# A change to a kernel

A Trainium2 kernel in raw Bass. Each change is traced through the code before it is run; then its result is given, and at the end why.

## The inputs

From the reference program:

~~~python
kernel_name = 'mk_flamingo_gated_d1_seqx_r4_f73c15'
~~~

The reference program's inputs, by name, type and shape:

~~~text
x: float32 [64, 128, 256]
ctx_768: float32 [64, 128, 192]
g_xattn: float32 [1]
g_ffn: float32 [1]
L0_xattn_wq: float32 [256, 256]
L0_xattn_bq: float32 [256]
L0_xattn_wk: float32 [192, 256]
L0_xattn_bk: float32 [256]
L0_xattn_wv: float32 [192, 256]
L0_xattn_bv: float32 [256]
L0_xattn_wo: float32 [256, 256]
L0_xattn_bo: float32 [256]
L0_ffn_router_w: float32 [32, 256]
L0_ffn_router_b: float32 [32]
L0_ffn_weights1: float32 [32, 256, 64]
L0_ffn_bias1: float32 [32, 64]
L0_ffn_weights2: float32 [32, 64, 256]
L0_ffn_bias2: float32 [32, 256]
~~~

## The kernel

This version passes the check below. Parts that the changes do not touch are left out, as marked.

~~~python
import concourse.bass as bass
from concourse import mybir
from concourse.alu_op_type import AluOpType as ALU
from contextlib import ExitStack
F32, F16, BF16 = mybir.dt.float32, mybir.dt.float16, mybir.dt.bfloat16
U32, I32 = mybir.dt.uint32, mybir.dt.int32
ACT = mybir.ActivationFunctionType
X = mybir.AxisListType.X
P = 128
BATCHES, D, DC = 64, 256, 192
HEADS, DH = 16, 16
E, H = 32, 64
GB = 4
GROUPS = BATCHES // GB
GT = GB * P
TOKENS = BATCHES * P
KT = D // P
HP = HEADS // 2
STACK = 3 * DH
# ... lines 20 to 23 left out
VW = DH + 2
WS = 8.0
# ... lines 26 to 38 left out
SLICE = E // GROUPS
class Group:
    def __init__(self, off):
        self.off = off
        self.par, self.tri = off % 2, off % 3
    def plus(self, d):
        return Group(self.off + d)
    def real(self):
        return 0 <= self.off < GROUPS
    def count(self, per, k=0):
        return self.off * per + k
    def halved(self, per, k=0):
        return (self.off // 2) * per + k
    def thirds(self, per, k=0):
        return (self.off // 3) * per + k
def wait(eng, sem, value):
    if isinstance(value, int) and value <= 0:
        return
    eng.wait_ge(sem, value)
def build(nc, x, ctx_t, g2, wq, bq, wk, bk, wv, bv, wo, bo, rw, rb, w1, b1, w2, b2, out):
    es = ExitStack()
    with es:
# ... lines 61 to 79 left out
        wq_s = sb("wq_s", [P, 2, KT, D], F16)
        wk_s = sb("wk_s", [P, 2, 2, D], F16)
        wv_s = sb("wv_s", [P, 2, 2, D], F16)
        wo_s = sb("wo_s", [P, 2, KT, D], F16)
        rw_s = sb("rw_s", [P, 2, KT, E], F16)
        rb_b = sb("rb_b", [P, E])
        bqk = sb("bqk", [P, 2, KT])
        bqk8 = sb("bqk8", [P, 2, KT])
        bvc = sb("bvc", [P, KT])
        gbias = sb("gbias", [P, D])
        gate = sb("gate", [P, 2])
        tg = sb("tg", [P, 2])
        b1c = sb("b1c", [P, E])
        b2hl = sb("b2hl", [E, 2, D], F16)
        w1s = sb("w1s", [P, 2, E * KT * P], F16)
        w2s = sb("w2s", [P, 2, E * D], F16)
        w1r = sb("w1r", [P, SLICE * KT * H])
        w2r = sb("w2r", [P, SLICE * D])
# ... lines 98 to 102 left out
        st1 = sb("st1", [P, GB, 6])
        mv1 = sb("mv1", [P, GB, 2])
# ... lines 105 to 128 left out
        wraw = xn2
        wraw2 = xres
        ot_flat = ot[:].rearrange("p a n -> p (a n)")
        bvb = ot_flat[:, 0:KT * P].rearrange("p (k n) -> p k n", k=KT)
        bo_b = ot_flat[:, 2 * P:2 * P + D]
        b2raw = ot_flat[0:E, 4 * P:4 * P + D]
        rw_raw = ot_flat[:, 6 * P:6 * P + KT * E].rearrange("p (k e) -> p k e", k=KT)
# ... lines 136 to 154 left out
        carry_v = sb("carry_v", [P, 4])
# ... lines 156 to 163 left out
        trow = w1r[0:1, 0:2 * P].bitcast(U32).rearrange("p (a b) -> p a b", a=2)
# ... lines 165 to 174 left out
        hs = ks[:].rearrange("p a k t -> p (a k t)")[:, 0:2 * P].rearrange("p (g t) -> p g t", g=2)
        S = [pb("S0"), pb("S1")]
# ... lines 177 to 183 stand in the diff
        s_ready s_max mt_ready m_done st_ready exp_done av_ready av_out o_ready nrm_r nrm_done at_ready
        at_hi at_lo xb_done y_ready x2_done ln2_st ln2_mv ln2_sm xn2_done x2t_ready x2t_hi x2t_lo
        lg_ready lg_done route hot_done rk_ready rk_read rk_link pos_done ids_done
        ew_r8 ew_hi ew_lo
        t_link p_rows t_cols t_tr t_rows
        f_norm f_t f_hi f_lo f_h f_hs f_hr f_hlo f_y f_yr f_out f_carry""".split()
        s_ = {n: sem(n) for n in names}
        x_in = [sem("x_in0"), sem("x_in1")]
        y_in = [sem("y_in0"), sem("y_in1")]
        xr_in = [sem("xr_in0"), sem("xr_in1")]
        ew_in = sem("ew_in")
# ... lines 195 to 216 left out
        def tiles_schedule(eng, fstep, lead, experts=(), scale=1):
            words, held = {}, {}
            def tiles(t):
                def get(d):
# ... lines 221 to 223 left out
                    if d in experts and j not in held:
                        held[j] = eng.snap(((words[j // PACK] >> (5 * (j % PACK))) & (E - 1)) * scale)
                    return (j, j % NG, j // NG, held.get(j))
                return get
            for t in range(-lead, TILES + 4):
                if experts and 0 <= t < TILES and t % PACK == 0:
                    words[t // PACK] = load_row(eng, 0, t // PACK, 1, E ** PACK - 1)[0]
# ... lines 231 to 238 stand in the diff
                wait(sp, s_["xn_done"], a.count(1))
                sp.dma_start(xin[:, :, :],
                             x[a.count(GB):a.count(GB, GB), :, :].rearrange("b p n -> p b n")).then_inc(x_in[a.par], 16)
                wait(sp, s_["y_hi"], a.count(3))
# ... lines 243 to 259 stand in the diff
                for t in range(KT):
                    sp.dma_start(kstk[64 * t + STACK:64 * t + STACK + 1, buf, :, :],
                                 ms_row[:].unsqueeze(1).to_broadcast([1, HP, GT])).then_inc(s_["row_in"], 16)
            sp.wait_ge(s_["row_in"], 16 * 6)
            def send_max(n1):
                if n1.real():
                    wait(sp, s_["m_done"], n1.count(1, 1))
                    for half in range(2):
                        sp.dma_start(qstk[64 * half + STACK:64 * half + STACK + 1, n1.tri, :, :],
                                     mrow[HP * half:HP * half + HP, :]).then_inc(m_in[n1.par], 16)
            def step(s):
                a, n1, g = s.plus(3), s.plus(1), s
                if s.off > -4:
                    load_x(s.plus(4))
                if a.real():
                    for t in range(KT):
                        wait(sp, s_["q_hi"], a.count(2, t + 1))
                        sp.dma_start(q_image[a.par, t, 1].rearrange("d j n -> j d n"), qs[:, 0, t, :]
                                     ).then_inc(q_out, 16)
                    for t in range(KT):
                        wait(sp, s_["q_lo"], a.count(2, t + 1))
                        sp.dma_start(q_image[a.par, t, 0].rearrange("d j n -> j d n"), qs[:, 1, t, :]
                                     ).then_inc(q_out, 16)
                    for t in range(KT):
                        wait(sp, s_["k_hi"], a.count(2, t + 1))
                        sp.dma_start(k_image[a.par, t, 0].rearrange("d j n -> j d n"), ks[:, 0, t, :]
                                     ).then_inc(k_out, 16)
                    for t in range(KT):
# ... lines 288 to 297 stand in the diff
                        for t in range(KT):
                            rows_of = 64 * t
# ... lines 300 to 305 left out
                    stack(qstk[:, a.tri, :, :], q_image[a.par], 1)
                    wait(sp, k_out, a.count(64, 64))
                    stack(kstk[:, a.tri, :, :], k_image[a.par], 0)
                if n1.real():
# ... lines 310 to 315 stand in the diff
            for n in range(2):
                sp.dma_start(b2s[n:n + 1, :], b2hl[:, n, :]).then_inc(s_["b2_rows"], 16)
# ... lines 318 to 351 left out
        def _(pool):
# ... lines 353 to 385 left out
            g_.affine_select(out=ident[:], in_=ident[:], compare_op=ALU.not_equal, fill=1.0, base=0,
                             pattern=[[1, P]], channel_multiplier=-1).then_inc(s_["pool_set"], 1)
            pool.wait_ge(s_["pool_set"], 1)
            def norm_scale(mv, st, ve, rs, nm, shift, k0):
                link = s_[st]
                g_.tensor_tensor(ve, mv[:, :, 1], eps_c[:], ALU.add).then_inc(link, 1)
# ... lines 392 to 394 left out
                g_.tensor_tensor(nm, mv[:, :, 0], rs, ALU.mult).then_inc(link, 1)
                wait(pool, link, k0(3))
                g_.tensor_tensor(shift, nm, minus[:], ALU.mult).then_inc(link, 1)
                wait(pool, link, k0(4))
            def step(s):
                nxt, a, p, g, f, r = s.plus(4), s.plus(3), s.plus(2), s, s.plus(-1), s.plus(-2)
                if a.real():
                    wait(pool, y_in[a.par], a.halved(16, 16))
                    wait(pool, s_["v_ready"], a.count(2))
                    wait(pool, s_["k_ready"], a.count(2))
                    zeros = zero_e[:, 0:1].to_broadcast([P, GT])
                    g_.tensor_tensor(ys[:, 0, :], yin[:, 0, :], zeros, ALU.add).then_inc(s_["y_t"], 1)
                    g_.tensor_tensor(ys[:, 2, :], yin[:, 1, :], zeros, ALU.add).then_inc(s_["y_t"], 1)
                    wait(pool, s_["y_t"], a.count(2, 2))
                    g_.tensor_tensor(ys[:, 1, :], yin[:, 0, :], ys[:, 0, :], ALU.subtract).then_inc(s_["y_hi"], 1)
                    wait(pool, s_["y_hi"], a.count(3, 1))
                    sent = a.plus(-6)
                    if sent.real():
# ... lines 413 to 428 stand in the diff
                    g_.tensor_tensor(ids[:], ids[:], group_c[:], ALU.add).then_inc(s_["ids_done"], 1)
                    norm_scale(mv2, "ln2_sm", ve2[:], x2[:, f.par, :, D], nm2[:], x2[:, f.par, :, D + 1], lambda k: f.count(4, k))
                    wait(pool, s_["ids_done"], f.count(2, 1))
                    g_.tensor_tensor(x2[:, f.par, :, D + 2].bitcast(I32), ids[:], zero_ids[:], ALU.add).then_inc(s_["ids_done"], 1)
                    wait(pool, s_["x2t_ready"], f.count(2))
                    carry(4 + s.par)
                    for b in range(GB):
                        last = g_.tensor_scalar(xn2[:, b, :], x2[:, f.par, b, 0:D], x2[:, f.par, b, D:D + 1],
                                                x2[:, f.par, b, D + 1:D + 2], ALU.mult, ALU.add)
                    last.then_inc(s_["xn2_done"], 1)
                if g.real():
                    wait(pool, xr_in[g.par], g.halved(16, 16))
                    if g.off == 0:
                        pool.wait_ge(s_["gb_done"], 1)
                    g_.tensor_tensor(xres[:, :, :], xres[:, :, :],
                                     gbias[:].unsqueeze(1).to_broadcast([P, GB, D]), ALU.add).then_inc(s_["xb_done"], 1)
                if r.real():
                    wait(pool, s_["pos_done"], r.count(1, 1))
                    carry(2 + s.par)
# ... lines 448 to 453 stand in the diff
                    wait(pool, s_["xt_ready"], nxt.count(2))
                    carry(s.par)
                    for b in range(GB):
                        last = g_.tensor_scalar(xn[:, b, :], xin[:, b, :], rs1[:, b:b + 1], ve1[:, b:b + 1],
                                                ALU.mult, ALU.add)
                    last.then_inc(s_["xn_done"], 1)
# ... lines 460 to 473 left out
        def _(act):
            a_ = nc.scalar
# ... lines 476 to 508 stand in the diff
                a_.activation(pt[:, c % NPT, :], ST[c % 2][:], ACT.Exp,
                              scale=0.25 / (WS * WS)).then_inc(s_["exp_done"], 1)
            def attn_out(g, b):
                act.wait_ge(s_["av_ready"], g.count(CHUNKS, 4 * b + 4))
                wait(act, s_["at_ready"], g.count(2))
                a_.copy(ot[:, b, :], AV[b % 2][:]).then_inc(s_["av_out"], 1)
            def max_row(n1):
                act.wait_ge(s_["mt_ready"], n1.count(1, 1))
                prev = n1.plus(-1)
                if prev.real():
                    wait(act, m_in[prev.par], prev.halved(32, 32))
                a_.activation(mrow[:, :], M[1][0:HEADS, :], ACT.Copy, scale=-1.0 / MS).then_inc(s_["m_done"], 1)
            def expert_raw(a):
                act.wait_ge(ew_in, a.count(32, 32))
                a_.activation(w1r[:], w1r[:], ACT.Copy, scale=WS).then_inc(s_["ew_r8"], 1)
                a_.activation(w2r[:], w2r[:], ACT.Copy, scale=WS).then_inc(s_["ew_r8"], 1)
            def expert_hi(a):
                act.wait_ge(s_["ew_r8"], a.count(2, 2))
                a_.copy(w1s[:, 0, a.count(SLICE * KT * P):a.count(SLICE * KT * P, SLICE * KT * P)].rearrange("p (c u n) -> p c u n", u=2, n=H),
                        w1r[:].rearrange("p (c n) -> p c n", n=H).unsqueeze(2).to_broadcast([P, SLICE * KT, 2, H])
                        ).then_inc(s_["ew_hi"], 1)
                a_.copy(w2s[:, 0, a.count(SLICE * D):a.count(SLICE * D, SLICE * D)], w2r[:]).then_inc(s_["ew_hi"], 1)
            def xt_hi(a, t):
                act.wait_ge(s_["xt_ready"], a.count(2, t + 1))
                wait(act, s_["y_ready"], a.count(2, -6))
                a_.copy(xt[:, 0, t, :], M[t][:]).then_inc(s_["xt_hi"], 1)
            def q_hi(a, t):
                act.wait_ge(s_["q_ready"], a.count(2, t + 1))
                wait(act, q_out, a.count(64))
                a_.activation(qs[:, 0, t, :], M[t][:], ACT.Identity, bias=bqk8[:, 0, t:t + 1]).then_inc(s_["q_hi"], 1)
            def k_hi(a, t):
                act.wait_ge(s_["k_ready"], a.count(2, t + 1))
                wait(act, k_out, a.count(64))
                a_.activation(ks[:, 0, t, :], M[t][:], ACT.Identity, bias=bqk8[:, 1, t:t + 1]).then_inc(s_["k_hi"], 1)
            def x2_whole(a, f, n, t):
                act.wait_ge(s_["x2t_ready"], f.count(2, n + 1))
                act.wait_ge(s_["y_ready"], f.count(2, 2))
                if a.real():
# ... lines 547 to 553 stand in the diff
                        if c % 4 == 2 and c > 4:
                            attn_out(g, c // 4 - 1)
                    if a.real() and c in XN_AT:
                        xt_hi(a, XN_AT[c])
                    if a.real() and c in Q_AT:
# ... lines 559 to 564 stand in the diff
                    attn_out(g, 3)
                if n1.real():
                    max_row(n1)
                if g.real():
# ... lines 569 to 572 left out
                    for t in range(KT):
                        act.wait_ge(s_["at_ready"], g.count(2, t + 1))
                        a_.copy(at[:, 0, t, :], S[t][:]).then_inc(s_["at_hi"], 1)
                if a.real():
                    for t in range(2):
                        act.wait_ge(s_["v_ready"], a.count(2, t + 1))
                        wait(act, s_["av_ready"], a.count(CHUNKS, -2 * CHUNKS))
                        heads = 2 * HEADS * VW
# ... lines 581 to 589 stand in the diff
                j, n, lap, e = t
                act.wait_ge(s_["f_t"], j + 1)
                wait(act, s_["f_h"], j + (-1))
                a_.copy(gx[:, n % 2, 0, :, :], S[n % 2][:, 0:D].rearrange("p (k t) -> p k t", k=KT)).then_inc(s_["f_hi"], 1)
            def hidden(t):
# ... lines 595 to 597 left out
                a_.activation(hs[:, n % 2, :], ST[n % 2][:, 0:P], ACT.Relu, bias=b1c[:, bass.ds(e, 1)],
                              scale=1.0 / WS).then_inc(s_["f_hs"], 1)
                a_.activation(hr[H:P, n % 2, :], ST[n % 2][H:P, 0:P], ACT.Relu, bias=b1c[H:P, bass.ds(e, 1)],
                              scale=1.0 / WS).then_inc(s_["f_hr"], 1)
            def relu_out(t):
# ... lines 603 to 605 left out
                a_.activation(yr[:, n % 2, :], AV[n % 2][:, 0:D], ACT.Relu, scale=1.0 / WS).then_inc(s_["f_yr"], 1)
# ... lines 607 to 611 left out
            tiles_schedule(act, fstep, lead=0, experts=(-2,))
        @block.vector
# ... lines 614 to 638 stand in the diff
                wait(dve, s_[st_sem], g.count(GB, GB))
# ... lines 640 to 645 stand in the diff
                    wait(dve, s_["mt_ready"], n1.count(1))
                b, cc = c // 4, c % 4
                v_.reduce_max(mx[:, b, CH * cc:CH * cc + CH], S[(c + 1) % 2][:].rearrange("p (h t) -> p h t", h=CH), X
                              ).then_inc(s_["s_max"], 1)
            def rank_post(r, n):
                link = s_["rk_link"]
                if n == 0:
                    dve.wait_ge(s_["rk_ready"], r.count(1, 1))
                    v_.tensor_tensor(posn[:], M[0][:, 0:GB * E].rearrange("p (b e) -> p b e", b=GB),
                                     run[:].unsqueeze(1).to_broadcast([P, GB, E]), ALU.add).then_inc(link, 1)
                    dve.wait_ge(link, r.count(3, 1))
                    v_.tensor_tensor(run[:], M[0][:, GB * E:GB * E + E], run[:], ALU.add).then_inc(s_["rk_read"], 1)
                    v_.tensor_tensor(posn[:], posn[:], hot[:], ALU.mult).then_inc(link, 1)
# ... lines 659 to 661 left out
                if n == 2:
                    dve.wait_ge(link, r.count(3, 3))
                    pr = r.plus(-1)
                    if pr.real():
                        wait(dve, scat[pr.par], pr.halved(16 * GB, 16 * GB))
                    v_.tensor_copy(posi[:], pos[:]).then_inc(s_["pos_done"], 1)
                    dve.wait_ge(s_["rk_read"], r.count(1, 1))
            def lo_part(dst, src, hi, ready, n, done, bias=None):
                dve.wait_ge(s_[ready], n)
                if bias is None:
                    v_.tensor_tensor(dst, src, hi, ALU.subtract).then_inc(s_[done], 1)
                else:
                    v_.scalar_tensor_tensor(out=dst, in0=src, scalar=bias, in1=hi, op0=ALU.add,
                                            op1=ALU.subtract).then_inc(s_[done], 1)
# ... lines 676 to 680 left out
            def route(r, n):
# ... lines 682 to 689 left out
                if n == 2:
                    dve.wait_ge(link, r.count(5, 2))
                    v_.tensor_tensor(pick[:], pick[:], ranks_e, ALU.mult).then_inc(link, 1)
# ... lines 693 to 695 left out
                if n == 4:
                    dve.wait_ge(link, r.count(5, 4))
                    v_.tensor_tensor(hot[:], ranks_e, first[:].unsqueeze(2).to_broadcast([P, GB, E]),
                                     ALU.is_equal).then_inc(link, 1)
                if n == 5:
                    dve.wait_ge(link, r.count(5, 5))
                    v_.tensor_tensor(hots[:], hot[:], sign_e[:].unsqueeze(1).to_broadcast([P, GB, E]), ALU.mult
                                     ).then_inc(s_["hot_done"], 1)
            def step(s):
                nxt, a, n1, g, f, r = s.plus(4), s.plus(3), s.plus(1), s, s.plus(-1), s.plus(-2)
                for c in range(CHUNKS):
                    if n1.real():
                        max_chunk(n1, c)
                    if f.real() and 1 <= c <= GB:
                        v_.bn_stats(st2[:, c - 1, :], x2[:, f.par, c - 1, 0:D]).then_inc(s_["ln2_st"], 1)
                    if f.real() and c == GB + 1:
                        wait(dve, s_["xn2_done"], f.count(1))
                        stats_2(st2, mv2, "ln2_st", "ln2_mv", f, 1)
# ... lines 714 to 719 left out
                        t = Q_AT[c - 1]
                        lo_part(qs[:, 1, t, :], M[t][:], qs[:, 0, t, :], "q_hi", a.count(2, t + 1), "q_lo", bqk8[:, 0, t:t + 1])
# ... lines 722 to 738 stand in the diff
                        for b in part:
                            dve.wait_ge(s_["o_ready"], g.count(4, b + 1))
                            v_.reciprocal(rec[:, b, :], banks[b][:, :, DH]).then_inc(s_["nrm_r"], 1)
                        for b in part:
                            dve.wait_ge(s_["nrm_r"], g.count(4, b + 1))
                            v_.tensor_tensor(an[:, b, :].rearrange("p (h d) -> p h d", d=DH), banks[b][:, :, 0:DH],
                                             rec[:, b, :].unsqueeze(2).to_broadcast([P, HEADS, DH]), ALU.mult
# ... lines 746 to 751 left out
                if g.real():
                    dve.wait_ge(s_["xb_done"], g.count(1, 1))
                    pg = g.plus(-2)
                    if pg.real():
                        wait(dve, scat[pg.par], pg.halved(16 * GB, 16 * GB))
                    for t in range(2):
                        dve.wait_ge(s_["y_ready"], g.count(2, t + 1))
                        v_.scalar_tensor_tensor(out=x2[:, g.par, 2 * t:2 * t + 2, 0:D],
                                                in0=M[t][:].rearrange("p (b n) -> p b n", b=2), scalar=1.0 / WS,
                                                in1=xres[:, 2 * t:2 * t + 2, :], op0=ALU.mult, op1=ALU.add
# ... lines 762 to 805 left out
            def normed(t):
# ... lines 807 to 809 left out
                v_.tensor_scalar(gn[:, n % 2, :], gt[:, n, 0:D], gt[:, n, D:D + 1], gt[:, n, D + 1:D + 2],
                                 ALU.mult, ALU.add).then_inc(s_["f_norm"], 1)
            def moved_lo(t):
                j, n, lap, e = t
                dve.wait_ge(s_["f_hi"], j + 1)
                v_.tensor_tensor(gx[:, n % 2, 1, :, :], S[n % 2][:, 0:D].rearrange("p (k t) -> p k t", k=KT),
                                 gx[:, n % 2, 0, :, :], ALU.subtract).then_inc(s_["f_lo"], 1)
            def hidden_lo(t):
                j, n, lap, e = t
                dve.wait_ge(s_["f_hr"], j + 1)
                v_.tensor_tensor(hs[H:P, n % 2, :], hr[H:P, n % 2, :], hs[H:P, n % 2, :], ALU.subtract
                                 ).then_inc(s_["f_hlo"], 1)
            def finish(t):
# ... lines 823 to 825 left out
                v_.scalar_tensor_tensor(out=yo[n], in0=yr[:, n % 2, :], scalar=tg[:, 1:2], in1=gt[:, n, 0:D],
                                        op0=ALU.mult, op1=ALU.add)
# ... lines 828 to 832 left out
                        stage(t)
            tiles_schedule(dve, fstep, lead=1)
# ... lines 835 to 848 stand in the diff
                    wait(pe, s_["at_lo"], n1.count(2, -2))
                if c >= 2:
                    pe.wait_ge(s_["s_max"], n1.count(CHUNKS, c - 1))
            def scores_t_wait(g, c):
                if c == 0:
                    pe.wait_ge(m_in[g.par], g.halved(32, 32))
                    nv = g.plus(2)
# ... lines 856 to 858 left out
            def score_pairs(n1, g, c):
# ... lines 860 to 866 left out
                for i in range(CH):
                    cols = slice(i * P, (i + 1) * P)
                    if n1.real():
                        row, hp = 64 * (cs // 2), CH * (cs % 2) + i
                        last = t_.matmul(S[(c + 1) % 2][:, cols], qstk[row:row + STACK, n1.tri, hp, tok],
                                         kstk[row:row + STACK, n1.tri, hp, tok], start=True, stop=True)
                        if i == CH - 1:
                            last.then_inc(s_["s_ready"], 1)
                    if g.real():
                        row, hp = 64 * (ct // 2), CH * (ct % 2) + i
                        last = t_.matmul(ST[c % 2][:, cols], kstk[row:row + STACK + 1, g.tri, hp, tok],
# ... lines 878 to 880 left out
            def times_v(g, c):
# ... lines 882 to 888 left out
                for i in range(CH):
                    h = (b * HEADS + CH * cc + i) * VW
                    last = t_.matmul(AV[b % 2][32 * i:32 * i + VW, cc * P:(cc + 1) * P], v[:, g.tri, h:h + VW],
                                     pt[:, c % NPT, i * P:(i + 1) * P], start=True, stop=True)
                last.then_inc(s_["av_ready"], 1)
            def max_t(n1, a, f):
# ... lines 895 to 899 left out
                for b in range(GB):
                    last = t_.transpose(M[1][0:HEADS, b * P:(b + 1) * P], mx[:, b, :], ident[:])
                last.then_inc(s_["mt_ready"], 1)
            def normed_t(a, n1, f, t):
# ... lines 904 to 910 left out
                for b in range(GB):
                    last = t_.transpose(M[t][:, b * P:(b + 1) * P], xn[:, b, t * P:(t + 1) * P], ident[:])
# ... lines 913 to 925 left out
            def x2_t(a, f, r, t):
# ... lines 927 to 934 left out
                for b in range(GB):
                    last = t_.transpose(M[t][:, b * P:(b + 1) * P], xn2[:, b, t * P:(t + 1) * P], ident[:])
                last.then_inc(s_["x2t_ready"], 1)
            def ranks(r, a):
# ... lines 939 to 947 left out
                for b in range(GB):
                    last = t_.matmul(M[0][:, GB * E:GB * E + E], ones[:], oh[:, b * E:(b + 1) * E],
# ... lines 950 to 953 left out
            def split_matmul(bank, pairs):
                for n, (w, m) in enumerate(pairs):
                    last = t_.matmul(bank, w, m, start=(n == 0), stop=(n == len(pairs) - 1))
                return last
            THREE = ((0, 0), (1, 0), (0, 1))
            def step(s):
# ... lines 960 to 975 left out
                def heads_back(b):
                    pe.wait_ge(s_["av_out"], g.count(4, b + 1))
                    bank = (S[0], S[1], AV[0], AV[1])[b]
                    for cc in range(4):
                        last = t_.transpose(bank[:, cc * P:(cc + 1) * P], ot[:, b, cc * P:(cc + 1) * P], ident[:])
                    last.then_inc(s_["o_ready"], 1)
                def values(b):
                    tok = slice(b * P, (b + 1) * P)
                    last = split_matmul(ST[b // 2][:, (b % 2) * D:(b % 2) * D + D],
                                        [(ys[:, j, tok], wv_s[:, i, t, :]) for i, t, j in
                                         ((0, 0, 0), (1, 0, 0), (0, 0, 1), (0, 1, 2), (1, 1, 2))])
                    if b % 2:
                        last.then_inc(s_["v_ready"], 1)
                if a.real():
                    if g.real():
                        pe.wait_ge(s_["exp_done"], g.count(CHUNKS, CHUNKS))
                    elif p.real():
# ... lines 993 to 998 stand in the diff
                    wait(pe, s_["s_max"], CHUNKS * GROUPS if not n1.real() else n1.count(CHUNKS, CHUNKS))
                    heads_back(0)
# ... lines 1001 to 1006 left out
                if f.real():
                    pe.wait_ge(s_["x2t_lo"], f.count(2, 2))
                    for b in range(GB):
                        tok = slice(b * P, (b + 1) * P)
                        last = split_matmul(M[0][:, b * E:(b + 1) * E],
                                            [(x2t[:, i, t, tok], rw_s[:, j, t, :]) for t in range(KT) for i, j in THREE])
                    last.then_inc(s_["lg_ready"], 1)
                if g.real():
                    pe.wait_ge(s_["nrm_done"], g.count(4, 4))
                    for t in range(KT):
                        for b in range(GB):
                            last = t_.transpose(S[t][:, b * P:(b + 1) * P], an[:, b, t * P:(t + 1) * P], ident[:])
                        last.then_inc(s_["at_ready"], 1)
                if a.real():
                    values(3)
                if g.real():
                    if f.real():
                        pe.wait_ge(s_["lg_done"], f.count(1, 1))
                    elif a.real():
                        pe.wait_ge(s_["k_lo"], a.count(2, 2))
                    if n1.real():
                        pe.wait_ge(s_["m_done"], n1.count(1, 1))
                    for t in range(KT):
                        pe.wait_ge(s_["at_lo"], g.count(2, t + 1))
                        for b in range(GB):
                            tok = slice(b * P, (b + 1) * P)
                            for n, (i, j) in enumerate(THREE):
                                last = t_.matmul(M[b // 2][:, (b % 2) * D:(b % 2) * D + D], at[:, i, t, tok], wo_s[:, j, t, :],
                                                 start=(t == 0 and n == 0 and b % 2 == 0),
                                                 stop=(t == KT - 1 and n == 2 and b % 2 == 1))
                            if t == KT - 1 and b % 2:
                                last.then_inc(s_["y_ready"], 1)
            schedule(step)
            pe.wait_ge(s_["t_cols"], 1)
            for n in range(2):
                last = t_.transpose(M[0][0:1, n * P:(n + 1) * P], eidx[:, n:n + 1], ident[:])
            last.then_inc(s_["t_tr"], 1)
            pe.wait_ge(s_["t_rows"], 1)
            pe.wait_ge(s_["ew_lo"], 2 * GROUPS)
            pe.wait_ge(s_["ew_hi"], 2 * GROUPS)
            pe.wait_ge(s_["b2_rows"], 32)
            def moved(t):
# ... lines 1049 to 1051 left out
                for k in range(KT):
                    last = t_.transpose(S[n % 2][:, k * P:(k + 1) * P], gn[:, n % 2, k * P:(k + 1) * P], ident[:])
# ... lines 1054 to 1079 left out
def kernel(x, ctx_768, g_xattn, g_ffn, L0_xattn_wq, L0_xattn_bq, L0_xattn_wk, L0_xattn_bk, L0_xattn_wv, L0_xattn_bv,
# ... lines 1081 to 1092 left out
    w1 = np.asarray(L0_ffn_weights1)
    w2 = np.asarray(L0_ffn_weights2)
# ... lines 1095 to 1119 left out
~~~

## The check

Each version is built for the chip and then run in the instruction-level simulator with its race detector on. The run must end, and the outputs must be finite and agree with the reference within bounds. A version can fail by a data race, a semaphore race, a deadlock, NaN or inf, wrong values, a read of memory that it has not written, or a refusal by the build. The simulator fills memory that was never written with NaN and refuses most reads of bytes that still belong to an earlier tile. The race detector takes semaphore waits and drains, with what follows from them, as order. Queue order serves between TensorE's matmuls and transposes, except in the row-tile case below; on another engine it does not order a compute instruction's write after an earlier compute instruction's read, whatever the distance. It also counts as data races, when nothing orders them, two engines on one PSUM bank and 32-partition quadrant, reads included; two matmuls from different row tiles of one tiling mode into one bank and quadrant; and two Pool instructions in which different Q7 cores both read or both write the same 16 partitions, the cores being counted from each operand's start partition. A wait on an engine's compute instruction covers its earlier compute instructions. Most reads of SBUF or PSUM bytes last written under another tensor's name are refused, padding included.

## Change 1, to the kernel above

~~~diff
--- before.py
+++ after.py
@@ -177,7 +177,7 @@
         ST = [pb("ST0"), pb("ST1")]
         AV = [pb("AV0"), pb("AV1")]
         M = [pb("M0"), pb("M1")]
-        names = """consts w_in w_in2 w_raw8 w_hi w_lo g_in tanh_done bias_in bv_wide bvwo_ready
+        names = """consts w_in w_in2 w_in3 bqk_in w_raw8 w_hi w_lo g_in tanh_done bias_in bv_wide bvwo_ready
         gb_a gb_done row_in pool_set av_set b2_hi b2_lo b2_rows
         ln1_st ln1_mv ln1_sm xn_done y_hi y_t xt_ready xt_hi xt_lo q_ready q_hi q_lo k_ready k_hi k_lo
         v_ready v_done
@@ -231,8 +231,6 @@
                 fstep(tiles(t))
         @block.sync
         def _(sp):
-            sp.dma_start(wraw[:, 0:2, :], wq.rearrange("(t p) n -> p t n", p=P)).then_inc(s_["w_in"], 16)
-            sp.dma_start(wraw[:, 2:4, :], wk.rearrange("(t p) n -> p t n", p=P)).then_inc(s_["w_in"], 16)
             def load_x(a):
                 if not a.real():
                     return
@@ -243,17 +241,16 @@
                 sp.dma_start(yin[:, :, :],
                              ctx_t[:, a.count(GT):a.count(GT, GT)].rearrange("(t p) n -> p t n", p=P)).then_inc(y_in[a.par], 16)
             load_x(Group(0))
-            sp.dma_start(gate[:, :], g2.partition_broadcast(P)).then_inc(s_["g_in"], 16)
-            sp.dma_start(bqk[:, 0, :], bq).then_inc(s_["bias_in"], 16)
-            sp.dma_start(bqk[:, 1, :], bk).then_inc(s_["bias_in"], 16)
+            sp.dma_start(bqk[:, 0, :], bq).then_inc(s_["bqk_in"], 16)
+            sp.dma_start(bqk[:, 1, :], bk).then_inc(s_["bqk_in"], 16)
+            sp.dma_start(wraw2[:, 0:2, :], wv.rearrange("(t p) n -> p t n", p=P)).then_inc(s_["w_in2"], 16)
             sp.dma_start(bvc[:, :], bv).then_inc(s_["bias_in"], 16)
             sp.dma_start(bo_b[:, :], bo.partition_broadcast(P)).then_inc(s_["bias_in"], 16)
             sp.dma_start(b1c[:, :], b1).then_inc(s_["bias_in"], 16)
             sp.dma_start(b2raw[:, :], b2).then_inc(s_["bias_in"], 16)
             sp.dma_start(rw_raw[:, :, :], rw.rearrange("(t p) n -> p t n", p=P)).then_inc(s_["bias_in"], 16)
             sp.dma_start(rb_b[:, :], rb.partition_broadcast(P)).then_inc(s_["bias_in"], 16)
-            sp.dma_start(wraw2[:, 0:2, :], wv.rearrange("(t p) n -> p t n", p=P)).then_inc(s_["w_in2"], 16)
-            sp.dma_start(wraw2[:, 2:4, :], wo.rearrange("(t p) n -> p t n", p=P)).then_inc(s_["w_in2"], 16)
+            sp.dma_start(wraw2[:, 2:4, :], wo.rearrange("(t p) n -> p t n", p=P)).then_inc(s_["w_in3"], 16)
             sp.wait_ge(s_["pool_set"], 1)
             sp.dma_start(rows[PADS:PADS + P, :], pad[:, :]).then_inc(pad_out, 16)
             for buf in range(3):
@@ -288,10 +285,6 @@
                         wait(sp, s_["k_lo"], a.count(2, t + 1))
                         sp.dma_start(k_image[a.par, t, 1].rearrange("d j n -> j d n"), ks[:, 1, t, :]
                                      ).then_inc(k_out, 16)
-                    wait(sp, s_["ew_r8"], a.count(2))
-                    wait(sp, s_["ew_lo"], a.count(2))
-                    sp.dma_start(w1r[:, :], w1[:, a.count(SLICE * KT * H):a.count(SLICE * KT * H, SLICE * KT * H)]).then_inc(ew_in, 16)
-                    sp.dma_start(w2r[:, :], w2[:, a.count(SLICE * D):a.count(SLICE * D, SLICE * D)]).then_inc(ew_in, 16)
                 send_max(n1)
                 if a.real():
                     def stack(dst, src, first):
@@ -310,6 +303,11 @@
                     wait(sp, s_["x2_done"], n1.count(2))
                     sp.dma_start(xres[:, :, :],
                                  x[n1.count(GB):n1.count(GB, GB), :, :].rearrange("b p n -> p b n")).then_inc(xr_in[n1.par], 16)
+                if a.real():
+                    wait(sp, s_["ew_r8"], a.count(2))
+                    wait(sp, s_["ew_lo"], a.count(2))
+                    sp.dma_start(w1r[:, :], w1[:, a.count(SLICE * KT * H):a.count(SLICE * KT * H, SLICE * KT * H)]).then_inc(ew_in, 16)
+                    sp.dma_start(w2r[:, :], w2[:, a.count(SLICE * D):a.count(SLICE * D, SLICE * D)]).then_inc(ew_in, 16)
             schedule(step)
             sp.wait_ge(s_["b2_lo"], 1)
             sp.wait_ge(s_["st_ready"], CHUNKS * GROUPS)
@@ -413,16 +411,6 @@
                         wait(pool, scat[sent.par], sent.halved(16 * GB, 16 * GB))
                     g_.tensor_tensor(ys[H:P, 2, :], yin[H:P, 1, :], ys[H:P, 2, :], ALU.subtract).then_inc(s_["y_hi"], 2)
                     wait(pool, s_["y_hi"], a.count(3, 3))
-                if p.real():
-                    wait(pool, s_["ew_hi"], p.count(2, 2))
-                    o1, c1 = p.count(SLICE * KT * P), SLICE * KT * P
-                    g_.tensor_tensor(w1s[:, 1, o1:o1 + c1].rearrange("p (c u n) -> p c u n", u=2, n=H),
-                                     w1r[:].rearrange("p (c n) -> p c n", n=H).unsqueeze(2).to_broadcast([P, SLICE * KT, 2, H]),
-                                     w1s[:, 0, o1:o1 + c1].rearrange("p (c u n) -> p c u n", u=2, n=H),
-                                     ALU.subtract).then_inc(s_["ew_lo"], 1)
-                    o2, c2 = p.count(SLICE * D), SLICE * D
-                    g_.tensor_tensor(w2s[:, 1, o2:o2 + c2], w2r[:], w2s[:, 0, o2:o2 + c2],
-                                     ALU.subtract).then_inc(s_["ew_lo"], 1)
                 if f.real():
                     wait(pool, s_["ln2_mv"], f.count(GB, GB))
                     wait(pool, s_["ids_done"], f.count(2))
@@ -448,6 +436,16 @@
                     for b in range(GB):
                         g_.indirect_dma_start(out=rows[:, :], out_offset=bass.IndirectOffsetOnAxis(ap=posi[:, b:b + 1], axis=0),
                                               in_=x2[:, r.par, b, :], in_offset=None).then_inc(scat[r.par], 16)
+                if p.real():
+                    wait(pool, s_["ew_hi"], p.count(2, 2))
+                    o1, c1 = p.count(SLICE * KT * P), SLICE * KT * P
+                    g_.tensor_tensor(w1s[:, 1, o1:o1 + c1].rearrange("p (c u n) -> p c u n", u=2, n=H),
+                                     w1r[:].rearrange("p (c n) -> p c n", n=H).unsqueeze(2).to_broadcast([P, SLICE * KT, 2, H]),
+                                     w1s[:, 0, o1:o1 + c1].rearrange("p (c u n) -> p c u n", u=2, n=H),
+                                     ALU.subtract).then_inc(s_["ew_lo"], 1)
+                    o2, c2 = p.count(SLICE * D), SLICE * D
+                    g_.tensor_tensor(w2s[:, 1, o2:o2 + c2], w2r[:], w2s[:, 0, o2:o2 + c2],
+                                     ALU.subtract).then_inc(s_["ew_lo"], 1)
                 if nxt.real():
                     wait(pool, s_["ln1_mv"], nxt.count(GB, GB))
                     norm_scale(mv1, "ln1_sm", ve1[:], rs1[:], nm1[:], ve1[:], lambda k: nxt.count(4, k))
@@ -476,33 +474,39 @@
             def scaled(raw):
                 for t in range(2):
                     a_.activation(raw[:, t, :], raw[:, t, :], ACT.Copy, scale=WS).then_inc(s_["w_raw8"], 1)
-            act.wait_ge(s_["g_in"], 16)
-            a_.activation(tg[:], gate[:], ACT.Tanh).then_inc(s_["tanh_done"], 1)
+            act.dma_start(wraw[:, 0:2, :], wq.rearrange("(t p) n -> p t n", p=P)).then_inc(s_["w_in"], 16)
+            act.dma_start(wraw[:, 2:4, :], wk.rearrange("(t p) n -> p t n", p=P)).then_inc(s_["w_in"], 16)
+            act.dma_start(gate[:, :], g2.partition_broadcast(P)).then_inc(s_["g_in"], 16)
             act.wait_ge(s_["w_in"], 32)
             scaled(wraw[:, 0:2, :])
             scaled(wraw[:, 2:4, :])
             act.wait_ge(s_["w_raw8"], 4)
             a_.copy(wq_s[:, 0, :, :], wraw[:, 0:2, :]).then_inc(s_["w_hi"], 1)
             a_.copy(wk_s[:, 0, :, :], wraw[:, 2:4, :]).then_inc(s_["w_hi"], 1)
-            act.wait_ge(s_["bias_in"], 16 * 8)
+            act.wait_ge(s_["bqk_in"], 32)
             a_.activation(bqk8[:], bqk[:], ACT.Copy, scale=WS).then_inc(s_["w_hi"], 1)
-            a_.activation(b2raw[:], b2raw[:], ACT.Copy, scale=WS).then_inc(s_["w_hi"], 1)
-            a_.activation(rw_raw[:], rw_raw[:], ACT.Copy, scale=WS).then_inc(s_["w_hi"], 1)
-            act.wait_ge(s_["w_hi"], 5)
-            a_.copy(b2hl[:, 0, :], b2raw[:]).then_inc(s_["b2_hi"], 1)
-            a_.copy(rw_s[:, 0, :, :], rw_raw[:]).then_inc(s_["b2_hi"], 1)
-            a_.copy(bvb[:], bvc[:].unsqueeze(2).to_broadcast([P, KT, P])).then_inc(s_["bv_wide"], 1)
-            act.wait_ge(s_["w_in2"], 32)
+            act.wait_ge(s_["w_hi"], 3)
+            act.wait_ge(s_["w_in2"], 16)
             scaled(wraw2[:, 0:2, :])
             act.wait_ge(s_["w_raw8"], 6)
             a_.copy(wv_s[:, 0, :, :], wraw2[:, 0:2, :]).then_inc(s_["w_hi"], 1)
-            act.wait_ge(s_["bvwo_ready"], 1)
-            act.wait_ge(s_["tanh_done"], 1)
-            a_.activation(wraw2[:, 2:4, :], wraw2[:, 2:4, :], ACT.Copy, scale=WS).then_inc(s_["w_raw8"], 1)
-            act.wait_ge(s_["w_raw8"], 7)
-            a_.activation(wraw2[:, 2:4, :], wraw2[:, 2:4, :], ACT.Identity, scale=tg[:, 0:1]).then_inc(s_["w_raw8"], 1)
-            act.wait_ge(s_["w_raw8"], 8)
-            a_.copy(wo_s[:, 0, :, :], wraw2[:, 2:4, :]).then_inc(s_["w_hi"], 1)
+            def late_weights():
+                act.wait_ge(s_["g_in"], 16)
+                a_.activation(tg[:], gate[:], ACT.Tanh).then_inc(s_["tanh_done"], 1)
+                act.wait_ge(s_["bias_in"], 16 * 6)
+                a_.copy(bvb[:], bvc[:].unsqueeze(2).to_broadcast([P, KT, P])).then_inc(s_["bv_wide"], 1)
+                a_.activation(b2raw[:], b2raw[:], ACT.Copy, scale=WS).then_inc(s_["w_hi"], 1)
+                a_.activation(rw_raw[:], rw_raw[:], ACT.Copy, scale=WS).then_inc(s_["w_hi"], 1)
+                act.wait_ge(s_["w_hi"], 6)
+                a_.copy(b2hl[:, 0, :], b2raw[:]).then_inc(s_["b2_hi"], 1)
+                a_.copy(rw_s[:, 0, :, :], rw_raw[:]).then_inc(s_["b2_hi"], 1)
+                act.wait_ge(s_["bvwo_ready"], 1)
+                act.wait_ge(s_["tanh_done"], 1)
+                a_.activation(wraw2[:, 2:4, :], wraw2[:, 2:4, :], ACT.Copy, scale=WS).then_inc(s_["w_raw8"], 1)
+                act.wait_ge(s_["w_raw8"], 7)
+                a_.activation(wraw2[:, 2:4, :], wraw2[:, 2:4, :], ACT.Identity, scale=tg[:, 0:1]).then_inc(s_["w_raw8"], 1)
+                act.wait_ge(s_["w_raw8"], 8)
+                a_.copy(wo_s[:, 0, :, :], wraw2[:, 2:4, :]).then_inc(s_["w_hi"], 1)
             def exp_chunk(g, c):
                 act.wait_ge(s_["st_ready"], g.count(CHUNKS, c + 1))
                 wait(act, s_["av_ready"], g.count(CHUNKS, c + 1 - NPT))
@@ -547,7 +551,7 @@
                     act.wait_ge(s_["q_ready"], a.count(2, 2))
                 a_.copy(x2t[:, 0, t, :], M[t][:]).then_inc(s_["x2t_hi"], 1)
             def step(s):
-                a, n1, g, f = s.plus(3), s.plus(1), s, s.plus(-1)
+                a, p, n1, g, f = s.plus(3), s.plus(2), s.plus(1), s, s.plus(-1)
                 for c in range(CHUNKS):
                     if g.real():
                         exp_chunk(g, c)
@@ -559,6 +563,10 @@
                         q_hi(a, Q_AT[c])
                     if a.real() and c in K_AT:
                         k_hi(a, K_AT[c])
+                    if p.real() and c == 9:
+                        expert_raw(p)
+                    if p.real() and c == 10:
+                        expert_hi(p)
                     if f.real() and c in X2_AT:
                         x2_whole(a, f, 1 - X2_AT[c], X2_AT[c])
                 if g.real():
@@ -581,9 +589,8 @@
                         vv = v[:, a.tri, t * heads:t * heads + heads].rearrange("p (h d) -> p h d", d=VW)[:, :, 0:DH]
                         a_.activation(vv, ST[t][:].rearrange("p (h d) -> p h d", d=DH), ACT.Copy,
                                       scale=1.0 / WS).then_inc(s_["v_done"], 1)
-                if a.real():
-                    expert_raw(a)
-                    expert_hi(a)
+                if s.off == -3:
+                    late_weights()
             schedule(step)
             act.wait_ge(s_["t_rows"], 1)
             def moved_hi(t):
@@ -614,25 +621,27 @@
         def _(dve):
             v_ = nc.vector
             def carry(site):
-                v_.tensor_copy(carry_v[:, site:site + 1], tg[:, 0:1])
+                v_.memset(carry_v[:, site:site + 1], 0.0)
             v_.memset(AV[0][:], 0.0)
             v_.memset(AV[1][:], 0.0).then_inc(s_["av_set"], 1)
-            dve.wait_ge(s_["w_hi"], 2)
-            v_.tensor_tensor(wq_s[:, 1, :, :], wraw[:, 0:2, :], wq_s[:, 0, :, :], ALU.subtract).then_inc(s_["w_lo"], 1)
-            v_.tensor_tensor(wk_s[:, 1, :, :], wraw[:, 2:4, :], wk_s[:, 0, :, :], ALU.subtract).then_inc(s_["w_lo"], 1)
-            dve.wait_ge(s_["b2_hi"], 2)
-            v_.tensor_tensor(b2hl[:, 1, :], b2raw[:], b2hl[:, 0, :], ALU.subtract).then_inc(s_["b2_lo"], 1)
-            v_.tensor_tensor(rw_s[:, 1, :, :], rw_raw[:], rw_s[:, 0, :, :], ALU.subtract).then_inc(s_["w_lo"], 1)
-            dve.wait_ge(s_["w_hi"], 6)
-            v_.tensor_tensor(wv_s[:, 1, :, :], wraw2[:, 0:2, :], wv_s[:, 0, :, :], ALU.subtract).then_inc(s_["w_lo"], 1)
-            dve.wait_ge(s_["bvwo_ready"], 1)
-            v_.tensor_tensor(gbias[:], AV[0][:, 0:D], bo_b[:], ALU.add).then_inc(s_["gb_a"], 1)
-            dve.wait_ge(s_["gb_a"], 1)
-            dve.wait_ge(s_["tanh_done"], 1)
-            v_.tensor_scalar(gbias[:], gbias[:], tg[:, 0:1], None, ALU.mult).then_inc(s_["gb_done"], 1)
-            dve.wait_ge(s_["w_hi"], 7)
-            v_.tensor_tensor(wo_s[:, 1, :, :], wraw2[:, 2:4, :], wo_s[:, 0, :, :], ALU.subtract).then_inc(s_["w_lo"], 1)
-            dve.wait_ge(s_["pool_set"], 1)
+            def early_weights():
+                dve.wait_ge(s_["w_hi"], 2)
+                v_.tensor_tensor(wq_s[:, 1, :, :], wraw[:, 0:2, :], wq_s[:, 0, :, :], ALU.subtract).then_inc(s_["w_lo"], 1)
+                v_.tensor_tensor(wk_s[:, 1, :, :], wraw[:, 2:4, :], wk_s[:, 0, :, :], ALU.subtract).then_inc(s_["w_lo"], 1)
+                dve.wait_ge(s_["w_hi"], 4)
+                v_.tensor_tensor(wv_s[:, 1, :, :], wraw2[:, 0:2, :], wv_s[:, 0, :, :], ALU.subtract).then_inc(s_["w_lo"], 1)
+                dve.wait_ge(s_["pool_set"], 1)
+            def late_weights():
+                dve.wait_ge(s_["b2_hi"], 2)
+                v_.tensor_tensor(b2hl[:, 1, :], b2raw[:], b2hl[:, 0, :], ALU.subtract).then_inc(s_["b2_lo"], 1)
+                v_.tensor_tensor(rw_s[:, 1, :, :], rw_raw[:], rw_s[:, 0, :, :], ALU.subtract).then_inc(s_["w_lo"], 1)
+                dve.wait_ge(s_["bvwo_ready"], 1)
+                v_.tensor_tensor(gbias[:], AV[0][:, 0:D], bo_b[:], ALU.add).then_inc(s_["gb_a"], 1)
+                dve.wait_ge(s_["gb_a"], 1)
+                dve.wait_ge(s_["tanh_done"], 1)
+                v_.tensor_scalar(gbias[:], gbias[:], tg[:, 0:1], None, ALU.mult).then_inc(s_["gb_done"], 1)
+                dve.wait_ge(s_["w_hi"], 7)
+                v_.tensor_tensor(wo_s[:, 1, :, :], wraw2[:, 2:4, :], wo_s[:, 0, :, :], ALU.subtract).then_inc(s_["w_lo"], 1)
             def x_stats(b):
                 v_.bn_stats(st1[:, b, :], xin[:, b, :]).then_inc(s_["ln1_st"], 1)
             def stats_2(st, mv, st_sem, mv_sem, g, k):
@@ -640,6 +649,12 @@
                 carry(2 * k + g.par)
                 for b in range(GB):
                     v_.bn_aggr(mv[:, b, :], st[:, b, :]).then_inc(s_[mv_sem], 1)
+            def next_stats(nxt):
+                dve.wait_ge(x_in[nxt.par], nxt.halved(16, 16))
+                wait(dve, s_["xn_done"], nxt.count(1))
+                for b in range(GB):
+                    x_stats(b)
+                stats_2(st1, mv1, "ln1_st", "ln1_mv", nxt, 0)
             def max_chunk(n1, c):
                 dve.wait_ge(s_["s_ready"], n1.count(CHUNKS, c + 1))
                 if c == 0:
@@ -722,17 +737,20 @@
                     if a.real() and c - 1 in K_AT:
                         t = K_AT[c - 1]
                         lo_part(ks[:, 1, t, :], M[t][:], ks[:, 0, t, :], "k_hi", a.count(2, t + 1), "k_lo", bqk8[:, 1, t:t + 1])
+                    if nxt.real() and a.real() and not n1.real() and c == 7:
+                        next_stats(nxt)
                     if r.real() and 0 < c - RANKS_AT < 4:
                         rank_post(r, c - RANKS_AT - 1)
                     if f.real() and c - 1 in X2_AT:
                         t = X2_AT[c - 1]
                         lo_part(x2t[:, 1, t, :], M[t][:], x2t[:, 0, t, :], "x2t_hi", f.count(2, 2 - t), "x2t_lo")
-                if nxt.real():
-                    dve.wait_ge(x_in[nxt.par], nxt.halved(16, 16))
-                    wait(dve, s_["xn_done"], nxt.count(1))
-                    for b in range(GB):
-                        x_stats(b)
-                    stats_2(st1, mv1, "ln1_st", "ln1_mv", nxt, 0)
+                if nxt.real() and n1.real():
+                    next_stats(nxt)
+                if s.off == -4:
+                    next_stats(nxt)
+                    early_weights()
+                if s.off == -3:
+                    late_weights()
                 if g.real():
                     banks = [bank[:].rearrange("p (h d) -> p h d", d=32) for bank in (S[0], S[1], AV[0], AV[1])]
                     for part in ((0, 1, 2), (3,)):
@@ -835,14 +853,15 @@
         @block.tensor
         def _(pe):
             t_ = nc.tensor
-            pe.wait_ge(s_["av_set"], 1)
-            pe.wait_ge(s_["bv_wide"], 1)
-            pe.wait_ge(s_["w_in2"], 32)
-            for t in range(KT):
-                last = t_.matmul(AV[0][:, 0:D], bvb[:, t, :], wraw2[:, 2 + t, :], start=(t == 0), stop=(t == KT - 1))
-            last.then_inc(s_["bvwo_ready"], 1)
             pe.wait_ge(s_["pool_set"], 1)
-            pe.wait_ge(s_["w_lo"], 5)
+            pe.wait_ge(s_["w_lo"], 3)
+            def late_weights():
+                pe.wait_ge(s_["av_set"], 1)
+                pe.wait_ge(s_["bv_wide"], 1)
+                pe.wait_ge(s_["w_in3"], 16)
+                for t in range(KT):
+                    last = t_.matmul(AV[0][:, 0:D], bvb[:, t, :], wraw2[:, 2 + t, :], start=(t == 0), stop=(t == KT - 1))
+                last.then_inc(s_["bvwo_ready"], 1)
             def scores_wait(n1, c):
                 if c == 0:
                     pe.wait_ge(stk[n1.tri], n1.thirds(128, 128))
@@ -993,6 +1012,11 @@
                         wait(pe, s_["v_done"], p.count(2, 2))
                     values(0)
                     values(1)
+                if s.off == -3:
+                    late_weights()
+                if s.off == -2:
+                    pe.wait_ge(s_["w_lo"], 5)
+                    pe.wait_ge(s_["gb_a"], 1)
                 if n1.real():
                     max_t(n1, a, f)
                 if g.real():
~~~

### Trace

1. Hunks, in order.
- Names: `w_in3` and `bqk_in` are added.
- Sync prologue: the `wq`, `wk` and `gate` loads leave this queue; `bq`, `bk` count on `bqk_in`; `wv` alone is on `w_in2`, `wo` alone on `w_in3`; `bias_in` now counts six loads.
- Sync step: the `w1r`/`w2r` loads move after the `xres` load.
- Pool step: the `ew_lo` block moves behind the scatter block.
- ACT prologue: takes three loads; gate, biases, router and `wo` work becomes `late_weights`.
- ACT step: `expert_raw`/`expert_hi` run for `p` at c = 9 and 10; `late_weights()` runs at the end of step -3.
- DVE: `carry` becomes a memset; weight work splits into `early_weights` (step -4) and `late_weights` (step -3); `next_stats` moves.
- PE: the prologue waits for `w_lo` 3; the AV[0] bias matmul becomes `late_weights` in step -3; step -2 waits on `w_lo` 5 and `gb_a` 1.

2. Semaphore totals. `w_in` gets two loads and ACT waits for 32. `bqk_in` gets two and ACT waits for 32. `w_in2` gets one, wait 16. `w_in3` gets one, wait 16 on PE. `bias_in` gets `bvc`, `bo_b`, `b1c`, `b2raw`, `rw_raw`, `rb_b`: 6 × 16 = 96, and `act.wait_ge(s_["bias_in"], 16 * 6)` matches. Every wait is for the full count, which the Trainium skill on DMA requires before data may be taken as landed.

3. `w_hi` numbering on ACT: wq 1, wk 2, bqk8 3, wv 4, then in late_weights b2raw 5, rw_raw 6, wo 7. The early DVE waits are 2 and 4, and the late one is 7. `act.wait_ge(s_["w_hi"], 6)` before `b2hl` agrees. `w_lo` runs wq 1, wk 2, wv 3, rw 4, wo 5, so PE's 3 and 5 agree as well. `w_raw8` still runs 4, 6, 7, 8.

4. Does `carry` as a memset read something unwritten? It reads nothing. The earlier form read `tg`, which is now written only in step -3, while `stats_2` calls `carry` in step -4. The memset removes that early read.

5. `next_stats` coverage. Step -4 covers group 0 by its own `if`. Steps -3 and -2 have `a` real and `n1` not real, so c = 7 covers groups 1 and 2. From step -1, `nxt.real() and n1.real()` covers the rest. At step -3 DVE waits on x_in[1]; sync's `load_x(1)` waits for `xn_done` 1 before the x load, which Pool gives at the end of its step -4. That needs `ln1_mv` 4 from DVE in step -4, already passed. No cycle is visible here.

6. Start of PE: it waits for `w_lo` 3. DVE gives this in `early_weights` of step -4, after `next_stats(nxt)`, whose inputs are the x load. ACT's side runs in its prologue: `w_in`, `bqk_in`, `w_in2`, with no dependence on PE. The third `w_lo` arrives.

7. Now step -3 across ACT and PE, with s = -3, so a = Group(0), while p = Group(-1), n1, g and f are not real. Program order on ACT, from the printed lines: the chunk loop with `xt_hi`, `q_hi`, `k_hi`; then
`if a.real(): for t in range(2): act.wait_ge(s_["v_ready"], a.count(2, t + 1))` with the `v` activations; then
`if s.off == -3: late_weights()`.
With off = 0 the two waits are for v_ready 1 and v_ready 2. The first ACT instruction that gives `bv_wide`, `a_.copy(bvb[:], ...)`, comes after the wait for 2.

8. Who raises `v_ready`? PE's `values(b)` ends with `if b % 2: last.then_inc(s_["v_ready"], 1)`. So `values(1)` gives 1 and `values(3)` gives 2. No other printed line raises it.

9. Program order on PE in the same step: `values(0)`, `values(1)`, then the new
`if s.off == -3: late_weights()`,
then the `n1`, `g` and `f` blocks, none real, and later
`if a.real(): values(3)`.
PE's `late_weights` starts with waits: `av_set` 1 (given by DVE's opening memset), then `pe.wait_ge(s_["bv_wide"], 1)`, then `w_in3` 16. `values(3)` is behind that wait in PE's stream.

10. Can `bv_wide` come from somewhere else? The ACT prologue used to hold the copy that raises it; the diff removes that line and places it solely in ACT's `late_weights`. The waits there before it are `g_in` 16 and `bias_in` 96, harmless loads, but the function is entered only after v_ready 2.
So PE holds at `bv_wide` ≥ 1 with `v_ready` = 1, and ACT holds at `v_ready` ≥ 2 with `bv_wide` = 0. Each engine executes its own instruction stream and a wait stops what follows; the Trainium skill's architecture overview says engines have their own program counters and synchronise only through semaphores. PE's reordering of weight loads does not carry a matmul of `values(3)` past the wait.

11. Could the left-out lines break the ring? The ones between PE's `heads_back(0)` and `if f.real():` lie behind `late_weights` too, so nothing there can run first. The printed `values(3)` call is explicit. An extra `v_ready` increment in hidden lines would contradict `g_.tensor_tensor(ys...)` waiting for `a.count(2)`, two per group. The ring stands on printed lines.

12. Does everybody get to this point? ACT needs xn, q and k work for group 0 in its chunk loop; PE issues those before `values(0)`. DVE's `q_lo` and `k_lo` need only ACT; c = 7's `next_stats` needs x_in[1] per step 5. PE's wait ahead of `values(0)` lies in the `g.real()`/`elif p.real()` branches, neither true for s = -3. The halt is therefore reached, and DVE then also stays at `b2_hi` 2, also raised in ACT's `late_weights`.

13. Remaining places, briefly. `xres` aliases `wraw2`; sync's first `xres` load is at step -1 with `x2_done` 0, so no wait there, but sync has by then waited on `q_hi` and `q_lo` for group 2, produced by ACT and DVE after their step -3 work, which covers their reads; PE's read is covered through `bvwo_ready` to ACT. `ot` aliases `bvb`, `bo_b`, `b2raw`, `rw_raw`; its first writer is `attn_out` at step 0, behind PE's step -2 waits on `w_lo` 5 and `gb_a` 1. `xn2` aliases `wraw`, read by DVE in step -4; Pool's write at f = 0 is behind its wait for `ln2_mv`, which later DVE compute instructions raise. Expert slices: `expert_raw(p)` waits `ew_in` 32 per group and sync's reload waits `ew_r8` and `ew_lo` totals. These do not add an earlier fault.

14. Weighing: the ring between ACT and PE in step -3 does not depend on timing, since both orders are fixed in the programs. No race or unwritten read was found before that point: the early loads land in fresh buffers, and their consumers wait for full counts. The forecast is that the run stops with PE waiting for `bv_wide` and ACT for the second `v_ready`, a deadlock.

Verdict before the run: it deadlocks (chance of passing: 4 in 100).

### Result

The version deadlocked.

~~~text
DeadlockException: Deadlock detected!
simulate(): machine quiescent with 15 timeline(s) still parked — deadlock:
  Core 0: PE waits for ACT, ACT waits for PE.
  The program has branches, so an instruction said to be still to come may never run.
  Core 0: PE is stuck at I-10286 (EventSemaphore, just before kernel.py:863): bv_wide (Sem111) is 0 and must be >= 1. ACT I-2970 (TensorCopy, ker
~~~

## Trying a fix

Step 9 already found it: PE, stuck at `bv_wide` 0 against 1, stands in its own `late_weights` ahead of `values(3)`; by step 7 ACT needs the second `v_ready` before it can copy `bvb`. The message is cut before ACT's wait. Calling PE's `late_weights` after `values(3)` cuts the ring.

~~~diff
--- before.py
+++ after.py
@@ -1013,6 +1013,4 @@
                     values(0)
                     values(1)
-                if s.off == -3:
-                    late_weights()
                 if s.off == -2:
                     pe.wait_ge(s_["w_lo"], 5)
@@ -1044,4 +1042,6 @@
                 if a.real():
                     values(3)
+                if s.off == -3:
+                    late_weights()
                 if g.real():
                     if f.real():
~~~

PE now raises `v_ready` 2 before it waits for `bv_wide`, so ACT reaches the copy, PE gives `bvwo_ready`, and ACT and DVE finish `w_hi` 7 and `w_lo` 5 ahead of PE's step -2 waits. No count changes. The moved expert loads and the reuse of `xres` and `ot` appear covered by waits. The main risk is a fault behind the deadlock, perhaps through left-out lines; a pass is the likelier outcome. Chance of passing: 76 in 100.

The patched version passed the check.

The pass confirms that the ring is gone and that no second fault shows behind it in the simulator; the patched version was not run on a chip. The patch cures the fault: only the place of one PE call changes, no wait or count is added, and the late weight work stays in step -3. By the printed orders, moving ACT's `late_weights()` ahead of its `v_ready` waits, with PE's call left in its place, would cut the ring too; that was not run.

## Why change 1 failed

The deciding rule comes from the code's program order and a skill page: each engine has its own instruction stream and meets the others only through semaphores, so a wait holds back the increments that stand behind it. Before the change both halves of the handshake ran in the prologues, ahead of any step, where no `v_ready` wait stood in front of them. A chip would hang too (not run).

The trace in hindsight. Steps 7 to 10 decided it, and they hold. Step 12, that group 0's transposes and projections precede `values(0)` on PE, rests on left-out lines; the message, with PE parked at `bv_wide`, confirms that PE got there. The printed part of the message does not name ACT's own wait: that it is the one for the second `v_ready` follows from the printed order, and the pass after moving PE's call behind `values(3)` bears it out. The alias checks in step 13 were not exercised by the failing run, which stopped earlier; the patched version, which differs only in the place of the call, speaks for them in the simulator.

To carry over. When prologue work with a handshake between two engines is moved into a step, write out both engines' order in that step and check that no wait ahead of an increment that the other engine needs can be met only by an increment that stands behind the other engine's wait for it.
